# A change to a kernel

A Trainium2 kernel in raw Bass. Each change is traced through the code before it is run; then its result is given, and at the end why.

## The inputs

The reference program's inputs, by name, type and shape:

~~~text
x: float32 [32, 128, 256]
ctx_1024: float32 [32, 128, 256]
mask_BxS2_ik0: int32 [32, 128]
g_xattn: float32 [2]
g_ffn: float32 [2]
L0_ffn_W: float32 [256, 256]
L0_ffn_Wp: float32 [64, 256]
L0_ffn_bp: float32 [64]
L0_ffn_sim: float32 [64, 4]
L0_ffn_temp: float32 [1]
L0_ffn_Wd0: float32 [1, 256]
L0_ffn_Wu0: float32 [256, 1]
L0_ffn_Wd1: float32 [2, 256]
L0_ffn_Wu1: float32 [256, 2]
L0_ffn_Wd2: float32 [4, 256]
L0_ffn_Wu2: float32 [256, 4]
L0_ffn_Wd3: float32 [8, 256]
L0_ffn_Wu3: float32 [256, 8]
L1_xattn_Wq: float32 [256, 256]
L1_xattn_Wk: float32 [256, 256]
L1_xattn_Wv: float32 [256, 256]
L1_xattn_Wo: float32 [256, 256]
L1_ffn_router_w: float32 [256, 8]
L1_ffn_w_in: float32 [8, 256, 256]
L1_ffn_b_in: float32 [8, 256]
L1_ffn_w_out: float32 [8, 256, 256]
L1_ffn_b_out: float32 [8, 256]
~~~

## The kernel

This version passes the check below. Parts that the changes do not touch are left out, as marked.

~~~python
import math
from contextlib import ExitStack
import concourse.bass as bass
from concourse import mybir
F32 = mybir.dt.float32
F16 = mybir.dt.float16
U32 = mybir.dt.uint32
I32 = mybir.dt.int32
ALU = mybir.AluOpType
ACT = mybir.ActivationFunctionType
AX = mybir.AxisListType.X
BATCH, S, D = 32, 128, 256
KT = D // 128
NP = BATCH // 2
HEADS, HD = 16, 16
PROJ = 64
RANKS = (1, 2, 4, 8)
NA = len(RANKS)
RSUM = sum(RANKS)
SMALL = PROJ + RSUM + NA
NE = 8
PROBS = 2
TOP = 2
TOKENS = BATCH * S
BLK = 256
SUB = BLK // 128
CAP = TOKENS + BLK
TILES = (TOP * TOKENS + NE * (BLK - 1)) // BLK
# ... lines 29 to 34 stand in the diff
CLAMP_MAX = 4.605170185988092
C_BASE, C_K, C_V, C_Q, C_SMALL = 0, 256, 512, 768, 1024
C_ROUTER = C_SMALL + SMALL
WCOLS = C_ROUTER + NE
K_CAP, K_ID = 0, NE
K_TRI = K_ID + NE
K_THR = K_TRI + NE * NE
K_BLK = K_THR + NE * (TOKENS // 128)
EARLY, EARLY_PAIRS = 16, 12
STAGES = (8, EARLY_PAIRS, 14, NP)
PLANNED = EARLY + -(-(TILES - EARLY) // CHUNK) * CHUNK
KCOLS = K_BLK + PLANNED
def need(eng, sem, count):
    if count > 0:
        eng.wait_ge(sem, count)
def build(nc, x, ctx, mask, gates_in, temp, bp, sim, wall, wp, wu, wo, w_in, b_in, w_out, b_out, decay, eye, before,
          routing, y_rows_in, left_rows_in, out):
    st = ExitStack()
    with st:
        def sb(name, shape, dt=F32):
            return st.enter_context(nc.sbuf_tensor(name, shape, dt))
        def bank(name, dt=F32):
            return st.enter_context(nc.psum_tensor(name, [128, 512], dt))
        def sem(name):
            return st.enter_context(nc.semaphore(name))
        ident = sb("ident", [128, 128])
        ident16 = sb("ident16", [128, 128], F16)
        decay_t = sb("decay_t", [128, 128])
        w_hi = sb("w_hi", [128, KT, WCOLS], F16)
        w_lo = sb("w_lo", [128, KT, WCOLS], F16)
        wo_t = sb("wo_t", [128, KT, D])
        wu_f32 = sb("wu_f32", [128, D])
        wu_parts = sb("wu_parts", [128, D], F16)
        small_bias = sb("small_bias", [128, SMALL])
        gates_raw = sb("gates_raw", [128, 4])
        tanh_g = sb("tanh_g", [128, 4])
        mask_i = sb("mask_i", [128, BATCH], I32)
        keep_all = sb("keep_all", [128, BATCH])
        minus_half = sb("minus_half", [128, 8])
        adapter_id = sb("adapter_id", [128, 2, RSUM])
        adapter_wt = sb("adapter_wt", [128, 2, NA])
        wp_t = sb("wp_t", [PROJ, D])
        sim_t = sb("sim_t", [PROJ, NA])
        sim_sq = sb("sim_sq", [PROJ, NA])
        sim_inv = sb("sim_inv", [PROJ, NA])
        sim_n = sb("sim_n", [PROJ, NA])
        temp_t = sb("temp_t", [PROJ, 1])
        temp_e = sb("temp_e", [PROJ, 1])
        bp_col = sb("bp_col", [PROJ, 1])
        bp_wide = sb("bp_wide", [PROJ, 128])
        ones = sb("ones", [PROJ, 128])
        xs = sb("xs", [128, BATCH, D])
        route = sb("route", [128, KCOLS])
        before_t = sb("before_t", [128, 128], F16)
        ones16 = sb("ones16", [128, 128], F16)
        gate_all = sb("gate_all", [128, BATCH, TOP])
        rdiff = sb("rdiff", [128, BATCH, NE])
        picks = sb("picks", [128, BATCH * TOP, NE])
        y_rows = sb("y_rows", [128, NP, 2 * TOP])
        left_rows = sb("left_rows", [128, BLOCKS])
        zeros = sb("zeros", [128, WIDE])
        seen = sb("seen", [128, len(STAGES), NE])
        cuts = sb("cuts", [128, len(STAGES) + 1, NE])
        added = sb("added", [128, len(STAGES), NE])
        ahead = sb("ahead", [128, len(STAGES)])
        end = sb("end", [128, len(STAGES), NE])
        starts = sb("starts", [128, len(STAGES) * NE + 1])
        skip = sb("skip", [128, len(STAGES) * NE])
        capped = sb("capped", [128, 2 * NE + 1])
        used = sb("used", [128, 2, NE])
        caps = sb("caps", [128, NE])
        last_end = sb("last_end", [128, NE + 1])
        last_on = sb("last_on", [128, NE])
        early_room = sb("early_room", [128, 2 * NE * (2 * 128 * EARLY_PAIRS // BLK + NE) + EARLY * 3 * NE])
        row_sum = sb("row_sum", [128, PLANNED - EARLY])
        row_at = sb("row_at", [128, PLANNED - EARLY])
        last_sum = sb("last_sum", [128, PLANNED - EARLY])
        again = sb("again", [128, PLANNED - EARLY])
        is_again = sb("is_again", [128, TILES - EARLY, SUB])
        owner = sb("owner", [128, PLANNED - EARLY])
        table = sb("table", [1, len(LINES), PLANNED], I32)
        bout_t = sb("bout_t", [128, NE, D])
        def two(name, shape, dt=F32):
            return [sb(f"{name}{i}", shape, dt) for i in range(2)]
        win_hi = sb("win_hi", [128, NE, KT, D], F16)
        win_lo = sb("win_lo", [128, NE, KT, D], F16)
        wout_hi = sb("wout_hi", [128, NE, KT, D], F16)
        wout_lo = sb("wout_lo", [128, NE, KT, D], F16)
        w_stage = two("w_stage", [128, KT, D])
        bin_t = sb("bin_t", [128, NE, KT])
        outer, front, pairs = sb, ExitStack(), ExitStack()
        def sb(name, shape, dt=F32):
            return pairs.enter_context(nc.sbuf_tensor(name, shape, dt))
        def two(name, shape, dt=F32):
            return [sb(f"{name}{i}", shape, dt) for i in range(2)]
        def right(name, shape, dt=F32):
            return front.enter_context(nc.sbuf_tensor(name, shape, dt, side="right"))
        def right_two(name, shape, dt=F32):
            return [right(f"{name}{i}", shape, dt) for i in range(2)]
        LN = "ABCE"
        xn_e = [outer(f"xn_E{i}", [128, 2 * TOP, WIDE]) for i in range(2)]
        slot_u = [outer(f"slot_u{i}", [128, 2 * TOP], U32) for i in range(2)]
        xt_hi = {"E": sb("xt_hi_E", [128, KT, 256], F16)}
        xt_lo = {"E": sb("xt_lo_E", [128, KT, 256], F16)}
        stats = {"E": sb("stats_E", [128, 2, 6])}
        mv = {"E": two("mv_E", [128, 2, 2])}
        var = {"E": two("var_E", [128, 2])}
        rstd = {"E": two("rstd_E", [128, 2])}
        shift = {"E": two("shift_E", [128, 2])}
        parts = two("parts", [128, len(KINDS), KT, 256], F16)
        k_stack = two("k_stack", [128, 4, KT, 256], F16)
        q_blank = two("q_stack", [128, HEADS * 128])
        q_stack = [q[:, :].bitcast(F16).rearrange("p (h g k c) -> p h g k c", h=2, g=4, k=KT) for q in q_blank]
        v_wide = two("v_wide", [128, 2, 8, 4, HD])
        prob = [sb(f"prob{i}", [128, 4, 2, 128]) for i in range(PROBS)]
        av = sb("av", [128, KT, 2, 128])
        rl = sb("rl", [128, 2, NE])
        rmax = sb("rmax", [128, 2, 8])
        rindex = sb("rindex", [128, 2, 8], U32)
        both = sb("both", [128, 2, NE], F16)
        rank = two("rank", [128, 3, NE])
        pick_row = sb("pick_row", [128, 2, TOP, NE])
        w_f32 = right("w_f32", [128, KT, WCOLS])
        x_in = right_two("x_in", [128, 2, D])
        c_in = right_two("c_in", [128, 2, D])
        kv = right_two("kv", [128, 2, D])
        x1 = right_two("x1", [128, 2, D])
        moved = right("moved", [128, 2, D])
        ln_gain = right_two("ln_gain", [128, 2])
        for k in "ABC":
            stats[k] = right(f"stats_{k}", [128, 2, 6])
            mv[k] = right_two(f"mv_{k}", [128, 2, 2])
            var[k] = right_two(f"var_{k}", [128, 2])
            rstd[k] = right_two(f"rstd_{k}", [128, 2])
            shift[k] = right_two(f"shift_{k}", [128, 2])
        xn = {k: right(f"xn_{k}", [128, 2, D]) for k in "BC"}
        for k in "BC":
            xt_hi[k] = right(f"xt_hi_{k}", [128, KT, 256], F16)
            xt_lo[k] = right(f"xt_lo_{k}", [128, KT, 256], F16)
        ct_hi = right("ct_hi", [128, KT, 256], F16)
        ct_lo = right("ct_lo", [128, KT, 256], F16)
        small = right("small", [128, 2, SMALL])
        square = right("square", [128, 2, PROJ])
        norm2 = right("norm2", [128, 2])
        norm2c = right("norm2c", [128, 2])
        inv_norm = right("inv_norm", [128, 2])
        lg = right("lg", [128, 2, NA])
        lmax = right("lmax", [128, 2])
        ldiff = right("ldiff", [128, 2, NA])
        lsig = right("lsig", [128, 2, NA])
        lsig_n = right("lsig_n", [128, 2, NA])
        lrec = right("lrec", [128, 2, NA])
        lexp = right("lexp", [128, 2, NA])
        lsum = right("lsum", [128, 2])
        ltop = right("ltop", [128, 2])
        lcode = right("lcode", [128, 2, NA])
        lwin = right("lwin", [128, 2])
        picked = right("picked", [128, 2, RSUM])
        down = right("down", [128, 2, RSUM])
        down_g = right("down_g", [128, 2, RSUM])
        down_parts = right("down_parts", [128, 2, 128], F16)
        down_t = right("down_t", [128, 2, 128], F16)
        front.close()
        def several(name, n, shape, dt=F32):
            return [st.enter_context(nc.sbuf_tensor(f"{name}{i}", shape, dt, side="right")) for i in range(n)]
        xb = several("xb", XB, [128, SUB, WIDE])
        xb_hi = several("xb_hi", 2, [128, KT, BLK], F16)
        xb_lo = several("xb_lo", 2, [128, KT, BLK], F16)
        h_f32 = several("h_f32", 2, [128, KT, BLK])
        h_hi = several("h_hi", 2, [128, KT, BLK], F16)
        h_lo = several("h_lo", 2, [128, KT, BLK], F16)
# ... lines 206 to 211 stand in the diff
        rexp = outer("rexp", [128, BATCH, NE])
        rsum = outer("rsum", [128, BATCH])
        rinv = outer("rinv", [128, BATCH])
        pick_exp = outer("pick_exp", [128, BATCH, TOP, NE])
        top_exp = outer("top_exp", [128, BATCH, TOP])
        y_got = [outer(f"y_got{i}", [128, 2, TOP * D]) for i in range(PICK_BUFS)]
        result = [outer(f"result{i}", [128, 2, D]) for i in range(PICK_BUFS)]
        names = ["R", "T", "J", "F", "G", "S0", "S1", "O"]
        P = {n: bank(f"ps_{n}") for n in names}
        bank_r = P["R"][:, :].rearrange("p (b d) -> p b d", b=2)
        bank_t = P["T"][:, :].rearrange("p (k b s) -> p k b s", k=KT, b=2)
        bank_j = P["J"][:, :].rearrange("p (k c) -> p k c", k=2)
        bank_f = P["F"][:, :].rearrange("p (b d) -> p b d", b=2)
        bank_g = P["G"]
        g_small = bank_g[:, 0:2 * SMALL].rearrange("p (b c) -> p b c", b=2)
        g_down = bank_g[:, G_DOWN:G_DOWN + 128].bitcast(F16).rearrange("p (b s) -> p b s", b=2)
        g_logits = bank_g[:, G_LOGITS:G_LOGITS + 2 * NE].rearrange("p (b e) -> p b e", b=2)
        g_rank = bank_g[:, G_RANK:G_RANK + 3 * NE].rearrange("p (b e) -> p b e", b=3)
        bank_s = [P[f"S{i}"][:, :].rearrange("p (n h s) -> p n h s", n=2, h=2) for i in range(2)]
        bank_av = P["O"][:, :].rearrange("p (k b s) -> p k b s", k=KT, b=2)
        bank_o = P["O"][:, :].rearrange("p (b d) -> p b d", b=2)
        xb_banks = [P[n][:, :].rearrange("p (k s) -> p k s", k=KT) for n in ("R", "T")]
        hid_banks = [P[n][:, :].rearrange("p (k s) -> p k s", k=KT) for n in ("F", "S0")]
        y_banks = [P[n][:, :].rearrange("p (b d) -> p b d", b=SUB) for n in ("J", "S1")]
        s_gates = sem("gates_and_temperature_loaded")
        s_sim = sem("similarities_loaded")
        s_decay = sem("decay_loaded")
        s_ident = sem("identity_loaded")
        s_small_bias = sem("projection_bias_loaded")
        s_const = sem("constants_loaded")
        s_wkv = sem("key_value_weights_loaded")
        s_wrest = sem("small_query_weights_loaded")
        s_wbase = sem("base_weights_loaded")
        s_wo = sem("output_weights_loaded")
        s_wup = sem("adapter_ups_loaded")
        s_zero = sem("zeroed")
        s_iota = sem("iotas_made")
        s_set = sem("setup_vector_steps")
        s_set_p = sem("setup_pool_steps")
        s_set_t = sem("setup_products")
        s_set_a = sem("setup_scalar_steps")
        s_whi = sem("weights_hi_made")
        s_wlo = sem("weights_lo_made")
        s_x = [sem(f"x_loaded{i}") for i in range(2)]
        s_c = [sem(f"ctx_loaded{i}") for i in range(2)]
        s_stats = {k: sem(f"stats_{k}_made") for k in LN}
        s_aggr = {k: sem(f"mean_{k}_made") for k in LN}
        s_var = {k: sem(f"variance_{k}_made") for k in LN}
        s_rstd = {k: sem(f"rstd_{k}_made") for k in LN}
        s_shift = {k: sem(f"shift_{k}_made") for k in LN}
        s_xn = {k: sem(f"normed_{k}") for k in "ABCE"}
        s_kv = sem("ctx_squared")
        s_scan = sem("running_sum_made")
        s_gain = sem("gain_A_made")
        s_moved = sem("sum_weighted")
        s_x1 = sem("x1_made")
        s_t = {k: sem(f"transposed_{k}") for k in "BCET"}
        s_hi = {k: sem(f"transposed_{k}_hi_copied") for k in "BCET"}
        s_lo = {k: sem(f"transposed_{k}_lo_copied") for k in "BCET"}
        s_small = sem("small_product_made")
        s_base = sem("base_product_made")
        s_small_got = sem("small_products_copied")
        s_square = sem("projection_squared")
        s_norm = sem("norm_clamped")
        s_inv = sem("inverse_norm_made")
        s_b = sem("adapter_gate_steps")
        s_lsig = sem("adapter_sigmoids_made")
        s_down = sem("gated_downs_split")
        s_down_t = sem("gated_downs_transposed")
        s_down_got = sem("transposed_downs_copied")
        s_up = sem("ups_added")
        s_x2 = sem("x2_made")
        s_part = {k: sem(f"{k}_product_made") for k in "kqv"}
        s_part_hi = {k: sem(f"{k}_hi_copied") for k in "kq"}
        s_part_lo = {k: sem(f"{k}_lo_copied") for k in "kq"}
        s_v_wide = sem("values_spread")
        s_kept = {k: [sem(f"{k}_parts_stored{i}") for i in range(2)] for k in "kq"}
        s_stacked = {k: [sem(f"{k}_stacked{i}") for i in range(2)] for k in "kq"}
        s_score = [sem(f"scores_made{i}") for i in range(2)]
        s_prob = [sem(f"probabilities_made{i}") for i in range(2)]
        s_pv = sem("values_weighted")
        s_av = sem("attended_copied")
        s_o = sem("attention_projected")
        s_x3 = sem("x3_made")
        s_logits = sem("logits_made")
        s_logits_got = sem("logits_copied")
        s_e = sem("router_steps")
        s_both = sem("choices_made")
        s_rank = sem("ranks_made")
        s_r = sem("rank_steps")
        s_slot = sem("slots_made")
        s_y_col = sem("output_rows_written")
        s_scat = [sem(f"rows_scattered{i}") for i in range(2)]
        s_ew = [sem(f"expert_weights_loaded{i}") for i in range(2)]
        s_eb = sem("expert_biases_loaded")
        s_ew_hi = sem("expert_weights_hi_made")
        s_ew_lo = sem("expert_weights_lo_made")
        s_rsig = sem("router_sigmoids_made")
        s_gate = sem("gate_steps")
        s_plan = sem("plan_steps")
        s_seen = sem("counts_kept")
        s_pad = sem("padding_zeroed")
        s_spare = sem("spare_rows_zeroed")
        s_xb = [sem(f"block_loaded{i}") for i in range(XB)]
        s_xb_t = sem("block_transposed")
        s_xb_hi = sem("block_hi_copied")
        s_xb_lo = sem("block_lo_copied")
        s_h = sem("hidden_product_made")
        s_gelu = sem("gelu_made")
        s_h_hi = sem("hidden_hi_made")
        s_h_lo = sem("hidden_lo_made")
        s_y = sem("expert_product_made")
        s_y_row = sem("output_rows_taken")
        s_y_out = sem("expert_output_made")
        s_y_kept = [sem(f"expert_output_scattered{i}") for i in range(YB)]
        s_got = [sem(f"outputs_loaded{i}") for i in range(PICK_BUFS)]
        s_half = sem("first_choice_added")
        s_scaled = sem("second_choice_scaled")
        s_sum = sem("choices_summed")
        s_fin = sem("output_made")
        s_out = [sem(f"output_stored{i}") for i in range(PICK_BUFS)]
# ... lines 333 to 361 left out
        def _(sp):
# ... lines 363 to 406 left out
            def load_block(i):
# ... lines 408 to 420 left out
                sp.dma_start(xb[n][:, :, :], store_x[bass.ds(row_at(i, 0), BLK), :]
                             .rearrange("(b p) c -> p b c", b=SUB)).then_inc(s_xb[n], 16)
            def load_outputs(n):
# ... lines 424 to 426 left out
                if n == 0 or tiles_of(n) > tiles_of(n - 1):
                    for i in range(YB):
                        sp.wait_ge(s_y_kept[i], 16 * SUB * len(range(i, tiles_of(n), YB)))
# ... lines 430 to 439 left out
            zero_rows = zeros[:, :].unsqueeze(1).broadcast_to([128, SUB, WIDE])
            def zero_first(e):
                sp.dma_start(store_x[CAP * e:CAP * e + BLK, :].rearrange("(b p) c -> p b c", b=SUB), zero_rows)\
                    .then_inc(s_pad, 16)
            def zero_spare(i):
                at = NE * CAP + BLK * i
                sp.dma_start(store_x[at:at + BLK, :].rearrange("(b p) c -> p b c", b=SUB), zero_rows)\
# ... lines 447 to 579 left out
            stack_queries(11)
            load_x(15)
            load_ctx(15)
            stack_keys(12)
            keep_parts("q", 12)
            stack_queries(12)
            keep_parts("k", 13)
            keep_parts("k", 14)
            load_matrix(14)
            keep_parts("q", 13)
            stack_keys(13)
            stack_queries(13)
            load_biases()
            stack_keys(14)
            keep_parts("q", 14)
            keep_parts("k", 15)
            stack_queries(14)
            load_matrix(15)
            stack_keys(15)
            keep_parts("q", 15)
            load_block(0)
            load_block(1)
            stack_queries(15)
            for i in range(2, TILES):
                load_block(i)
                if i >= READ_AT:
                    load_outputs(i - READ_AT)
                    store_pair(i - READ_AT + 1 - PICK_BUFS)
            for n in range(TILES - READ_AT, NP):
                load_outputs(n)
                store_pair(n + 1 - PICK_BUFS)
            for n in range(NP + 1 - PICK_BUFS, NP):
                store_pair(n)
            for i in range(PICK_BUFS):
                sp.wait_ge(s_out[i], 16 * len(range(i, NP, PICK_BUFS)))
        @block.gpsimd
        def _(pool):
            def small_constants():
                pool.memset(minus_half[:, :], -0.5).then_inc(s_set_p, 1)
                at = 0
                for a, r in enumerate(RANKS):
                    pool.memset(adapter_id[:, :, at:at + r], float(NA - a)).then_inc(s_iota, 1)
                    pool.memset(adapter_wt[:, :, a:a + 1], float(NA - a)).then_inc(s_iota, 1)
                    at += r
                pool.memset(ones16[:, :], 1.0).then_inc(s_iota, 1)
                pool.wait_ge(s_set_p, 1)
            def inverse_root(k, p):
                q = p % 2
                pool.wait_ge(s_var[k], p + 1)
                pool.tensor_tensor(rstd[k][q][:, :], var[k][q][:, :], minus_half[:, 0:2], ALU.pow)\
                    .then_inc(s_rstd[k], 1)
            def inverse_norm(p):
                pool.wait_ge(s_norm, p + 1)
                pool.tensor_tensor(inv_norm[:, :], norm2c[:, :], minus_half[:, 0:2], ALU.pow).then_inc(s_inv, 1)
            def squared(p):
                q = p % 2
                pool.wait_ge(s_c[q], 16 * (p // 2 + 1))
                need(pool, s_scan, p - 1)
                pool.tensor_tensor(kv[q][:, :, :], c_in[q][:, :, :], c_in[q][:, :, :], ALU.mult).then_inc(s_kv, 1)
            def make_x1(p):
                q = p % 2
                for b in range(2):
                    pool.wait_ge(s_moved, 2 * p + b + 1)
                    pool.tensor_tensor(x1[q][:, b, :], moved[:, b, :], x_in[q][:, b, :], ALU.add).then_inc(s_x1, 1)
            def scatter(p, at):
                q = p % 2
                pool.wait_ge(s_slot, p + 1)
                pool.wait_ge(s_y_col, p + 1)
                if p == 0:
                    pool.wait_ge(s_pad, 16 * NE)
                pool.indirect_dma_start(store_x, bass.IndirectOffsetOnAxis(slot_u[q][:, at:at + 1], 0),
                                        xn_e[q][:, at, :], None).then_inc(s_scat[q], 16)
            def sum_choices(n):
                k = n % PICK_BUFS
                pool.wait_ge(s_half, 2 * n + 2)
                pool.wait_ge(s_scaled, n + 1)
                pool.tensor_tensor(result[k][:, 1, :], result[k][:, 1, :], y_got[k][:, 1, D:TOP * D], ALU.add)\
                    .then_inc(s_sum, 1)
            def keep_block(i, b):
                n = i % YB
# ... lines 660 to 665 stand in the diff
                pool.memset(v_wide[q][:, :, :, :, :], 0.0).then_inc(s_iota, 1)
            def similarity_roots():
                pool.wait_ge(s_set, 3)
                pool.tensor_tensor(sim_inv[:, :], sim_sq[:, :], minus_half[0:PROJ, 0:NA], ALU.pow).then_inc(s_set_p, 1)
            small_constants()
            blank_queries(0)
            inverse_root("A", 0)
            squared(0)
            squared(1)
            inverse_root("A", 1)
            make_x1(0)
            similarity_roots()
            inverse_root("B", 0)
            blank_values(0)
            blank_queries(1)
            blank_values(1)
            squared(2)
            inverse_norm(0)
            make_x1(1)
            inverse_root("A", 2)
            inverse_root("B", 1)
            inverse_root("C", 0)
            squared(3)
            make_x1(2)
            inverse_norm(1)
            inverse_root("A", 3)
            inverse_root("B", 2)
            inverse_root("C", 1)
            make_x1(3)
            squared(4)
            inverse_norm(2)
            inverse_root("A", 4)
            inverse_root("B", 3)
            inverse_root("C", 2)
            inverse_root("E", 0)
            make_x1(4)
            inverse_norm(3)
            inverse_root("B", 4)
            squared(5)
            inverse_root("C", 3)
            inverse_root("A", 5)
            inverse_root("E", 1)
            inverse_norm(4)
            make_x1(5)
            scatter(0, 3)
            squared(6)
            inverse_root("A", 6)
# ... lines 713 to 725 stand in the diff
            inverse_root("C", 5)
            inverse_root("A", 7)
            scatter(1, 0)
            inverse_root("E", 3)
            inverse_norm(6)
# ... lines 731 to 746 stand in the diff
            inverse_root("B", 8)
# ... lines 748 to 753 stand in the diff
            squared(10)
            inverse_root("A", 10)
# ... lines 756 to 763 stand in the diff
            make_x1(10)
            scatter(5, 3)
            inverse_root("A", 11)
            scatter(5, 2)
            inverse_root("B", 10)
# ... lines 769 to 774 stand in the diff
            inverse_norm(10)
            make_x1(11)
            scatter(6, 3)
            inverse_root("A", 12)
# ... lines 779 to 785 stand in the diff
            inverse_norm(11)
            squared(13)
# ... lines 788 to 797 stand in the diff
            inverse_norm(12)
            inverse_root("B", 13)
            scatter(8, 3)
            squared(14)
# ... lines 802 to 807 stand in the diff
            make_x1(14)
            scatter(9, 3)
            squared(15)
            inverse_root("A", 15)
# ... lines 812 to 879 stand in the diff
        def _(act):
            act.dma_start(ident[:, :], eye).then_inc(s_ident, 16)
            act.dma_start(decay_t[:, :], decay).then_inc(s_decay, 16)
            act.dma_start(gates_raw[:, :], gates_in.partition_broadcast(128)).then_inc(s_gates, 16)
            act.dma_start(temp_t[:, :], temp.partition_broadcast(PROJ)).then_inc(s_gates, 16)
            act.dma_start(sim_t[:, :], sim).then_inc(s_sim, 16)
            act.dma_start(bp_col[:, :], bp.rearrange("(p a) -> p a", a=1)).then_inc(s_sim, 16)
            act.dma_start(wp_t[:, :], wp).then_inc(s_sim, 16)
            act.dma_start(small_bias[:, 0:PROJ], bp.partition_broadcast(128)).then_inc(s_small_bias, 16)
            def gates_tanh():
                act.wait_ge(s_gates, 32)
                act.activation(tanh_g[:, :], gates_raw[:, :], ACT.Tanh).then_inc(s_set_a, 1)
            def temperature_exp():
                act.wait_ge(s_set, 1)
                act.activation(temp_e[:, :], temp_e[:, :], ACT.Exp).then_inc(s_set_a, 1)
            def weights_hi(loaded, c, n):
                act.wait_ge(loaded, 16)
                act.activation(w_hi[:, :, c:c + n], w_f32[:, :, c:c + n], ACT.Copy).then_inc(s_whi, 1)
            def hi(k, p, dst):
                act.wait_ge(s_t[k], p + 1)
                act.activation(dst.rearrange("p k (b s) -> p k b s", b=2), bank_t, ACT.Copy).then_inc(s_hi[k], 1)
            def normed(k, p, src, dst):
                q = p % 2
                act.wait_ge(s_shift[k], p + 1)
                for b in range(2):
                    act.activation(dst(b), src(b), ACT.Identity, bias=shift[k][q][:, b:b + 1],
                                   scale=rstd[k][q][:, b:b + 1]).then_inc(s_xn[k], 1)
            def gained(p):
                q = p % 2
                act.wait_ge(s_shift["A"], p + 1)
                need(act, s_x2, p - 1)
                for b in range(2):
                    act.activation(x1[q][:, b, :], x_in[q][:, b, :], ACT.Identity, bias=shift["A"][q][:, b:b + 1],
                                   scale=ln_gain[q][:, b:b + 1]).then_inc(s_xn["A"], 1)
            def normed_b(p):
                need(act, s_t["B"], p)
                normed("B", p, lambda b: x1[p % 2][:, b, :], lambda b: xn["B"][:, b, :])
            def normed_c(p):
                need(act, s_t["C"], p)
                normed("C", p, lambda b: xs[:, 2 * p + b, :], lambda b: xn["C"][:, b, :])
            def normed_e(p):
                need(act, s_scat[p % 2], 16 * 2 * TOP * (p // 2))
                normed("E", p, lambda b: xs[:, 2 * p + b:2 * p + b + 1, :].broadcast_to([128, TOP, D]),
                       lambda b: xn_e[p % 2][:, TOP * b:TOP * b + TOP, 0:D])
            def output_rows(p):
                need(act, s_scat[p % 2], 16 * 2 * TOP * (p // 2))
                if p == 0:
                    act.wait_ge(s_const, 16 * N_CONST)
                act.activation(xn_e[p % 2][:, :, D:WIDE], y_rows[:, p, :].unsqueeze(2), ACT.Copy).then_inc(s_y_col, 1)
            def hi_b(p):
                need(act, s_base, p)
                hi("B", p, xt_hi["B"][:, :, :])
            def hi_c(p):
                need(act, s_part["q"], p)
                hi("C", p, xt_hi["C"][:, :, :])
            def hi_e(p):
                need(act, s_logits, p)
                hi("E", p, xt_hi["E"][:, :, :])
            def hi_ctx(p):
                need(act, s_part["k"], p)
                need(act, s_part["v"], p)
                hi("T", p, ct_hi[:, :, :])
            def part_hi(k, p):
                q = p % 2
                act.wait_ge(s_part[k], p + 1)
                need(act, s_kept[k][q], 16 * (p // 2))
                act.activation(parts[q][:, 2 * "kq".index(k), :, :], bank_j, ACT.Copy).then_inc(s_part_hi[k], 1)
            def sigmoids(p, m, n):
                act.wait_ge(s_score[n], 4 * p + m + 1)
                need(act, s_pv, 4 * p + m + 1 - PROBS)
                act.activation(prob[m % PROBS][:, 2 * n:2 * n + 2, :, :], bank_s[n], ACT.Sigmoid,
                               scale=float(HD) ** -0.5).then_inc(s_prob[n], 1)
            def gate_sigmoids(p):
                act.wait_ge(s_b, len(B_ORDER) * p + B_ORDER.index("diff") + 1)
                act.activation(lsig[:, :, :], ldiff[:, :, :], ACT.Sigmoid).then_inc(s_lsig, 1)
                act.activation(lsig_n[:, :, :], ldiff[:, :, :], ACT.Sigmoid, scale=-1.0).then_inc(s_lsig, 1)
            def copy_down(p):
                act.wait_ge(s_down_t, p + 1)
                need(act, s_up, p)
# ... lines 959 to 1441 left out
        def _(pe):
# ... lines 1443 to 1588 left out
            def transpose_block(i):
# ... lines 1590 to 1594 left out
                for b in range(SUB):
# ... lines 1596 to 1624 left out
            def layer2(i, b):
# ... lines 1626 to 1639 left out
                if b == SUB - 1:
# ... lines 1641 to 2121 left out
            for i in range(6, TILES + 2):
# ... lines 2123 to 2127 left out
                for b in range(SUB):
                    layer2(i - 2, b)
        @block.vector
        def _(dve):
# ... lines 2132 to 2158 left out
            def variances(k, p):
                dve.wait_ge(s_aggr[k], 2 * p + 2)
                dve.tensor_scalar(var[k][p % 2][:, :], mv[k][p % 2][:, :, 1], LN_EPS, None, ALU.add)\
# ... lines 2162 to 2203 left out
            def copy_small(p):
                dve.wait_ge(s_small, p + 1)
                dve.tensor_tensor(small[:, :, :], g_small, small_bias[:, :].unsqueeze(1)
                                  .broadcast_to([128, 2, SMALL]), ALU.add).then_inc(s_small_got, 1)
            def squares(p):
                dve.wait_ge(s_small_got, p + 1)
                for b in range(2):
                    dve.tensor_tensor_reduce(square[:, b, :], small[:, b, 0:PROJ], small[:, b, 0:PROJ], 1.0, 0.0,
                                             ALU.mult, ALU.add, norm2[:, b:b + 1]).then_inc(s_square, 1)
# ... lines 2213 to 2248 left out
            def adapter_sum(p):
                b_step(p, "exp")
                dve.tensor_reduce(lsum[:, :], lexp[:, :, :], AX, ALU.add).then_inc(s_b, 1)
# ... lines 2252 to 2267 left out
            def make_x2(p):
                dve.wait_ge(s_up, p + 1)
                dve.scalar_tensor_tensor(out=xs[:, 2 * p:2 * p + 2, :], in0=bank_f, scalar=tanh_g[:, 2:3],
                                         in1=x1[p % 2][:, :, :], op0=ALU.mult, op1=ALU.add).then_inc(s_x2, 1)
            def make_x3(p):
                dve.wait_ge(s_o, p + 1)
                dve.scalar_tensor_tensor(out=xs[:, 2 * p:2 * p + 2, :], in0=bank_o, scalar=tanh_g[:, 1:2],
                                         in1=xs[:, 2 * p:2 * p + 2, :], op0=ALU.mult, op1=ALU.add).then_inc(s_x3, 1)
# ... lines 2276 to 2309 left out
            def router_both(p):
# ... lines 2311 to 2313 left out
                dve.tensor_tensor(both[:, :, :], picks4[:, :, 0, :], picks4[:, :, 1, :], ALU.add).then_inc(s_both, 1)
            def rank_rows(p):
# ... lines 2316 to 2318 left out
                dve.tensor_tensor(rank[p % 2][:, :, :], g_rank, so_far.broadcast_to([128, 3, NE]), ALU.add)\
# ... lines 2320 to 2328 left out
            def slots(p):
                dve.wait_ge(s_r, RANK_STEPS * p + 2)
                need(dve, s_scat[p % 2], 16 * 2 * TOP * (p // 2))
                with nc.allow_low_precision(reason="row numbers are whole"):
                    dve.tensor_reduce(slot_u[p % 2][:, :].rearrange("p (b k) -> p b k", b=2), pick_row[:, :, :, :], AX,
                                      ALU.add).then_inc(s_slot, 1)
            def const(c, n):
                return route[:, c:c + n]
            full_rows = const(K_THR, NE * (TOKENS // 128)).rearrange("p (e j u) -> p e j u", e=NE, u=SUB)[:, :, :, 0]
# ... lines 2338 to 2352 left out
            def early_plan():
# ... lines 2354 to 2365 left out
                step(dve.tensor_reduce(cuts[:, 1:k + 1, :], over[:, :, :, :], AX, ALU.add))
# ... lines 2367 to 2370 left out
                step(dve.tensor_reduce(ahead[:, 0:k], cuts[:, 0:k, :], AX, ALU.add))
                yield
                after(2)
                step(dve.scalar_tensor_tensor(out=stage_base(k), in0=over_stages(const(K_ID, NE), k), scalar=float(CAP // BLK),
                                              in1=cuts[:, 0:k, :], op0=ALU.mult, op1=ALU.add))
# ... lines 2376 to 2380 left out
                step(dve.tensor_reduce(end[:, 0:k, :], gained[:, :, :, :], AX, ALU.add))
# ... lines 2382 to 2385 left out
                step(dve.tensor_tensor(end[:, 0:k, :], end[:, 0:k, :], ahead[:, 0:k].unsqueeze(2).broadcast_to([128, k, NE]),
                                       ALU.add))
# ... lines 2388 to 2401 left out
                step(dve.tensor_reduce(row_sum[:, 0:n], passed[:, :, :], AX, ALU.add))
# ... lines 2403 to 2406 left out
                step(dve.tensor_tensor(row_sum[:, 0:n], row_sum[:, 0:n], const(K_BLK, n), ALU.add))
                yield
                step(dve.tensor_scalar(caps[:, :], const(K_CAP, NE), float(CAP), None, ALU.add))
# ... lines 2410 to 2421 left out
                step(dve.tensor_reduce(owner[:, 0:n], beyond[:, :, :], AX, ALU.add))
# ... lines 2423 to 2435 left out
                step(dve.tensor_tensor(cuts[:, 0, :], used[:, 0, :], used[:, 1, :], ALU.add))
                yield
            def final_plan():
# ... lines 2439 to 2451 left out
                step(dve.scalar_tensor_tensor(out=last_end[:, 0:NE], in0=seen[:, k - 1, :], scalar=float(BLK),
                                              in1=const(K_CAP, NE), op0=ALU.max, op1=ALU.add))
                yield
                after(1)
                step(dve.tensor_reduce(cuts[:, 1:, :], over[:, :, :, :], AX, ALU.add))
# ... lines 2457 to 2466 left out
                step(dve.tensor_reduce(ahead[:, :], cuts[:, 0:k, :], AX, ALU.add))
# ... lines 2468 to 2472 left out
                step(dve.scalar_tensor_tensor(out=stage_base(k), in0=over_stages(const(K_ID, NE), k), scalar=float(CAP // BLK),
                                              in1=cuts[:, 0:k, :], op0=ALU.mult, op1=ALU.add))
                yield
                after(8)
                step(dve.tensor_reduce(end[:, :, :], gained[:, :, :, :], AX, ALU.add))
# ... lines 2478 to 2481 left out
                step(dve.tensor_tensor(end[:, :, :], end[:, :, :], ahead[:, :].unsqueeze(2).broadcast_to([128, k, NE]), ALU.add))
# ... lines 2483 to 2493 left out
                step(dve.tensor_reduce(row_sum[:, :], passed[:, :, :], AX, ALU.add))
                yield
                after(16)
                step(dve.scalar_tensor_tensor(out=row_sum[:, :], in0=const(K_BLK, n), scalar=cuts[:, 0, 0:1],
                                              in1=row_sum[:, :], op0=ALU.add, op1=ALU.add))
# ... lines 2499 to 2511 left out
                step(dve.tensor_reduce(owner[:, :], beyond[:, :, :], AX, ALU.add))
                yield
                after(20)
                step(dve.tensor_reduce(last_sum[:, :], lasts[:, :, :], AX, ALU.add))
# ... lines 2516 to 2519 left out
                step(dve.tensor_scalar(last_sum[:, :], last_sum[:, :], last_end[:, 0:1], -float(BLK), ALU.add, ALU.add))
# ... lines 2521 to 2539 left out
                step(dve.tensor_tensor(is_again[:, :, :], left_rows[:, 0:SUB].unsqueeze(1).broadcast_to([128, late, SUB]),
                                       again[:, 0:late].unsqueeze(2).broadcast_to([128, late, SUB]), ALU.is_lt))
                yield
                after(30)
                step(dve.scalar_tensor_tensor(out=left_rows[:, SUB * EARLY:], in0=is_again[:, :, :].rearrange("p i b -> p (i b)"),
                                              scalar=float(AGAIN), in1=left_rows[:, SUB * EARLY:], op0=ALU.mult,
                                              op1=ALU.add))
                yield
            def choice_gates():
# ... lines 2549 to 2559 left out
                step(dve.tensor_reduce(rsum[:, :], rexp[:, :, :], AX, ALU.add))
# ... lines 2561 to 2568 left out
                step(dve.tensor_reduce(top_exp[:, :, :], pick_exp[:, :, :, :], AX, ALU.add))
# ... lines 2570 to 2583 left out
            def take_rows(i):
                n = i % YB
                dve.wait_ge(s_xb[i % XB], 16 * (i // XB + 1))
                if i >= YB:
                    dve.wait_ge(s_y_kept[n], 16 * SUB * (i // YB))
                if i == EARLY:
                    dve.wait_ge(s_plan, EARLY_STEPS + 1 + PLAN_STEPS)
                dve.tensor_tensor(y_row[n][:, :].unsqueeze(2), xb[i % XB][:, :, D:WIDE],
                                  left_rows[:, SUB * i:SUB * i + SUB].unsqueeze(2), ALU.max).then_inc(s_y_row, 1)
# ... lines 2593 to 2600 left out
            def add_bias(i):
# ... lines 2602 to 2604 left out
                if i >= YB:
                    dve.wait_ge(s_y_kept[n], 16 * SUB * (i // YB))
                dve.wait_ge(s_y, i + 1)
                dve.tensor_tensor(y_out[n][:, :, :], y_banks[side(i)], out_biases[:, bass.ds(at, D)].unsqueeze(1)
                                  .broadcast_to([128, SUB, D]), ALU.add).then_inc(s_y_out, 1)
            def add_first(n, b):
# ... lines 2611 to 2616 left out
                dve.scalar_tensor_tensor(out=result[k][:, b, :], in0=y_got[k][:, b, 0:D],
                                         scalar=gate_all[:, 2 * n + b, 0:1], in1=xs[:, 2 * n + b, :], op0=ALU.mult,
                                         op1=ALU.add).then_inc(s_half, 1)
            def add_second(n):
                k = n % PICK_BUFS
                dve.wait_ge(s_half, 2 * n + 1)
                dve.scalar_tensor_tensor(out=result[k][:, 0, :], in0=y_got[k][:, 0, D:TOP * D],
                                         scalar=gate_all[:, 2 * n, 1:2], in1=result[k][:, 0, :], op0=ALU.mult,
                                         op1=ALU.add).then_inc(s_fin, 1)
# ... lines 2626 to 2634 left out
            def scaled_similarities():
                dve.wait_ge(s_set_p, 2)
# ... lines 2637 to 3643 left out
def kernel(**inputs):
    import numpy as np
    import concourse.bacc as bacc
    from concourse.bass_utils import run_bass_kernel_spmd as run
# ... lines 3648 to 3684 left out
~~~

## The check

Each version is built for the chip and then run in the instruction-level simulator with its race detector on. The run must end, and the outputs must be finite and agree with the reference within bounds. A version can fail by a data race, a semaphore race, a deadlock, NaN or inf, wrong values, a read of memory that it has not written, or a refusal by the build. The simulator fills memory that was never written with NaN and refuses most reads of bytes that still belong to an earlier tile.

## Change 1, to the kernel above

~~~diff
--- before.py
+++ after.py
@@ -29,6 +29,7 @@
 BLOCKS = SUB * TILES
 SPARES = TILES - TOP * TOKENS // BLK
 LEFT = BLOCKS * 128
+PAUSE = 800
 XB, YB, CHUNK = 5, 5, 8
 WIDE = D + 1
 LN_EPS = 1e-5
@@ -206,6 +207,7 @@
         y_out = several("y_out", YB, [128, SUB, D])
         y_row = several("y_row", YB, [128, SUB], U32)
         pairs.close()
+        pause_t = outer("pause_t", [128, PAUSE])
         rsig = outer("rsig", [128, BATCH, NE])
         rsig_n = outer("rsig_n", [128, BATCH, NE])
         rrec = outer("rrec", [128, BATCH, NE])
@@ -660,6 +662,8 @@
                 pool.wait_ge(s_y_out, i + 1)
                 pool.indirect_dma_start(store_y, bass.IndirectOffsetOnAxis(y_row[n][:, b:b + 1], 0),
                                         y_out[n][:, b, :], None).then_inc(s_y_kept[n], 16)
+            def pause():
+                pool.memset(pause_t[:, :], 0.0)
             def blank_queries(q):
                 pool.memset(q_blank[q][:, :], 0.0).then_inc(s_iota, 1)
             def blank_values(q):
@@ -713,13 +717,16 @@
             inverse_root("B", 5)
             inverse_root("C", 4)
             scatter(0, 2)
+            pause()
             scatter(0, 0)
+            pause()
             scatter(0, 1)
             inverse_root("E", 2)
             squared(7)
             inverse_norm(5)
             make_x1(6)
             scatter(1, 3)
+            pause()
             scatter(1, 2)
             inverse_root("B", 6)
             scatter(1, 1)
@@ -731,16 +738,19 @@
             inverse_root("A", 8)
             make_x1(7)
             scatter(2, 3)
+            pause()
             scatter(2, 0)
             inverse_root("B", 7)
             inverse_root("C", 6)
             squared(8)
             scatter(2, 2)
+            pause()
             scatter(2, 1)
             inverse_root("E", 4)
             inverse_norm(7)
             make_x1(8)
             scatter(3, 3)
+            pause()
             scatter(3, 0)
             squared(9)
             inverse_root("A", 9)
@@ -748,6 +758,7 @@
             inverse_root("C", 7)
             inverse_root("E", 5)
             scatter(3, 2)
+            pause()
             scatter(3, 1)
             inverse_norm(8)
             make_x1(9)
@@ -756,8 +767,11 @@
             inverse_root("B", 9)
             inverse_root("C", 8)
             scatter(4, 3)
+            pause()
             scatter(4, 2)
+            pause()
             scatter(4, 0)
+            pause()
             scatter(4, 1)
             inverse_root("E", 6)
             inverse_norm(9)
@@ -769,6 +783,7 @@
             inverse_root("C", 9)
             squared(11)
             scatter(5, 0)
+            pause()
             scatter(5, 1)
             inverse_root("E", 7)
             squared(12)
@@ -779,7 +794,9 @@
             inverse_root("B", 11)
             inverse_root("C", 10)
             scatter(6, 2)
+            pause()
             scatter(6, 1)
+            pause()
             scatter(6, 0)
             inverse_root("E", 8)
             make_x1(12)
@@ -788,10 +805,12 @@
             inverse_root("A", 13)
             inverse_root("B", 12)
             scatter(7, 3)
+            pause()
             scatter(7, 1)
             inverse_root("C", 11)
             inverse_root("E", 9)
             scatter(7, 2)
+            pause()
             scatter(7, 0)
             make_x1(13)
             inverse_root("A", 14)
@@ -802,6 +821,7 @@
             scatter(8, 0)
             inverse_root("C", 12)
             scatter(8, 2)
+            pause()
             scatter(8, 1)
             inverse_root("E", 10)
             inverse_norm(13)
@@ -812,68 +832,110 @@
             inverse_root("B", 14)
             inverse_root("C", 13)
             scatter(9, 2)
+            pause()
             scatter(9, 0)
+            pause()
             scatter(9, 1)
             inverse_root("E", 11)
             inverse_norm(14)
             make_x1(15)
             scatter(10, 3)
+            pause()
             scatter(10, 1)
             inverse_root("B", 15)
             inverse_root("C", 14)
             scatter(10, 0)
+            pause()
             scatter(10, 2)
             inverse_root("E", 12)
             inverse_norm(15)
             scatter(11, 3)
             inverse_root("C", 15)
             scatter(11, 2)
+            pause()
             scatter(11, 1)
+            pause()
             scatter(11, 0)
+            pause()
             scatter(12, 3)
+            pause()
             scatter(12, 1)
             inverse_root("E", 13)
             scatter(12, 2)
+            pause()
             scatter(12, 0)
             inverse_root("E", 14)
             scatter(13, 3)
+            pause()
             scatter(13, 2)
+            pause()
             scatter(13, 0)
+            pause()
             scatter(13, 1)
             inverse_root("E", 15)
             scatter(14, 3)
+            pause()
             keep_block(0, 0)
+            pause()
             keep_block(0, 1)
+            pause()
             keep_block(1, 0)
+            pause()
             keep_block(1, 1)
+            pause()
             scatter(14, 0)
+            pause()
             scatter(15, 3)
+            pause()
             scatter(15, 0)
+            pause()
             keep_block(2, 0)
+            pause()
             keep_block(2, 1)
+            pause()
             scatter(14, 1)
+            pause()
             keep_block(3, 0)
+            pause()
             keep_block(3, 1)
+            pause()
             keep_block(4, 0)
+            pause()
             keep_block(4, 1)
+            pause()
             scatter(14, 2)
+            pause()
             keep_block(5, 0)
+            pause()
             keep_block(5, 1)
+            pause()
             keep_block(6, 0)
+            pause()
             keep_block(6, 1)
+            pause()
             scatter(15, 2)
+            pause()
             keep_block(7, 0)
+            pause()
             keep_block(7, 1)
+            pause()
             keep_block(8, 0)
+            pause()
             keep_block(8, 1)
+            pause()
             keep_block(9, 0)
+            pause()
             scatter(15, 1)
+            pause()
             keep_block(9, 1)
             for i in range(10, TILES):
-                for b in range(SUB):
-                    keep_block(i, b)
+                pause()
+                keep_block(i, 0)
                 if i >= ADD_AT - 2:
                     sum_choices(i - ADD_AT + 2)
+                else:
+                    pause()
+                keep_block(i, 1)
             for n in range(TILES + 2 - ADD_AT, NP):
                 sum_choices(n)
         @block.scalar
~~~

### Trace

1. The hunks, in order.
 - Constant `PAUSE = 800`.
 - `pause_t = outer("pause_t", [128, PAUSE])`, fp32, 3200 bytes per partition, allocated after `pairs.close()` and before `rsig`.
 - `def pause()`: `pool.memset(pause_t[:, :], 0.0)`, with no wait and no increment.
 - Pool schedule for pairs 0 to 15: `pause()` calls between many of the `scatter` calls, the first after `scatter(0, 2)`. Each touches only `pause_t`.
 - Pool schedule from `scatter(14, 3)`: `pause()` between scatters and `keep_block` calls. The order of scatters and keeps stays as it was.
 - Final loop for `i` from 10: `pause(); keep_block(i, 0)`, then `sum_choices` or another `pause()`, then `keep_block(i, 1)`. `sum_choices` moves ahead of the second scatter of block `i`.

2. Is the memset itself legal? The operand is a `[128, 800]` fp32 SBUF tile starting at a 4-byte multiple, written by GpSimd. The Trainium skill's GPSIMD page lists `memset` among that engine's operations, and its ban concerns PSUM only. The name `pause_t` is bound in `build` before the block functions run. Nothing reads `pause_t`, so uninitialised data is not a question. Legality closes.

3. Is there space? The new bytes belong to the late layout, which holds the `outer` tensors, the `several` tensors on the right and the late tensors from `rsig` on.
 - Large early parts: `xs` 32768, the four expert weight tensors 32768, `bout_t` 8192, `w_hi` and `w_lo` 8920, `xn_e` 8224, `w_stage` 4096. With the smaller tensors the left side comes to about 115,000 bytes, with `LINES` not printed.
 - Right side: `xb` 5 x 2056 = 10280, `y_out` 10240, `xb_hi`, `xb_lo`, `h_hi`, `h_lo` 8192, `h_f32` 4096, `y_row` 40, together 32848.
 - Late tensors without `y_got` and `result`: about 6700. Each `PICK_BUFS` buffer adds 4096 + 2048 = 6144.

 Against about 208 KiB usable, roughly 58,000 bytes remain before those buffers, so 3200 more fits unless `PICK_BUFS` is 9 or more. Its value is left out, so no exact total can be formed. No refusal is shown.

4. Which bytes are `pause_t`? `outer` is the first `sb`, which enters tensors on `st`. The second `sb` enters them on `pairs`. `xn_e` and `slot_u` are the last left-side `outer` tensors before `xt_hi = {"E": sb("xt_hi_E", ...)}`, the first tensor of `pairs`. `pairs.close()` then leaves every `pairs` context, and a tensor is deallocated when its context exits. The next left-side allocation is `pause_t`, so it starts where `xt_hi_E` started. Counted from there:
 - `xt_hi_E`: 2 x 256 x 2 = 1024 bytes, 0 to 1023.
 - `xt_lo_E`: 1024 to 2047.
 - `stats_E`: 48 bytes from 2048.
 - `mv_E0/1` of 16 bytes each, and `var_E0/1`, `rstd_E0/1`, `shift_E0/1` of 8 bytes each, end at 2176 unpadded. Padding each to 32 bytes would end them at 2368.
 - `parts0`, from there past 3200.

 So a 3200-byte `pause_t` covers the whole E working set and the first part of `parts0`. These Python objects stay in use: closing `pairs` happens while the layout is being built, not at run time. The aliasing is sound only for late users whose accesses are ordered after the last accesses of the `pairs` tensors whose bytes they cover.

5. When does the first memset run? Pool order is `inverse_root("E", 1)`, `inverse_norm(4)`, `make_x1(5)`, `scatter(0, 3)`, `squared(6)`, `inverse_root("A", 6)`, `inverse_root("B", 5)`, `inverse_root("C", 4)`, `scatter(0, 2)`, `pause()`. This is pair 0's scatter, with 15 pairs still to pass through the E stage. The waits behind it are `pool.wait_ge(s_slot, p + 1)` and `pool.wait_ge(s_y_col, p + 1)` with p = 0, plus the padding wait `s_pad >= 16 * NE`. The root waits reach `s_var["E"] >= 2`.

6. Could those waits order it against users of `xt_hi_E`? For pair 1 the Scalar engine runs `hi_e(1)`: `need(act, s_logits, 1)` and `act.wait_ge(s_t["E"], 2)`, then an ACTIVATE into `xt_hi["E"]`. The first `pause()` has no wait on `s_hi["E"]`, and ACT has no wait on any increment from `pause()`, since it makes none. `s_slot >= 1` is raised by pair 0's `slots`. These waits alone do not order Scalar's write and Pool's memset of the same 1024 bytes; orders passed on through other engines are not followed here. The PE lines that read these tensors for the logits are left out.

7. Does a neighbouring Pool result suffer too? `inverse_root("E", 1)` writes `rstd["E"][1]` and increments `s_rstd["E"]`. `normed_e(1)` on Scalar then reads `scale=rstd[k][q][:, b:b + 1]` after `s_shift["E"] >= 2`, for both values of `b`. The memset over the same bytes follows on Pool, and the increment `s_xn["E"]` of `normed_e(1)` is not waited on directly between the root and the pause. If some pause comes before such a read, a zero scale could reach `xn_e`, giving wrong values. `var["E"]`, written by the Vector engine's `variances("E", p)`, and `parts[0]`, written by `part_hi("k", p)` for even p, may have a gap of this kind at some pause.

8. A middle and a last trip. The `pause()` after `scatter(7, 3)` comes before `inverse_root("E", 9)`, so stage E of pair 9 onward is still ahead. Later, `pause()` runs after `scatter(13, 3)` with `inverse_root("E", 15)` still to come. Around block keeps the memset may fall after the last E access, but that does not help the earlier calls. The overlap recurs over most of the run.

9. Do the memsets harm one another? Several unordered writes of zero to `pause_t` come from one engine. Elementwise work keeps Q7 core k on partitions 16k to 16k+15, each core finishes its share of one instruction before starting its share of the next, and no result is read. For the values written this closes; whether the race detector accepts unordered writes of one engine stays open.

10. The final loop. With `n = i - ADD_AT + 2`, `sum_choices(n)` waits for `s_half >= 2n + 2` and `s_scaled >= n + 1` before `keep_block(i, 1)` is issued. Could that close a cycle? `load_outputs` waits for all scatters of `tiles_of(n)` blocks, and the add steps follow those loads. `ADD_AT`, `READ_AT`, `tiles_of` and the Vector engine's loop are left out, so whether block `i` itself is needed cannot be decided. No deadlock is shown. At i = 38 `keep_block(38, 1)` is still issued after the sum, so every keep is present.

11. Weighing. The unordered memset over live `xt_hi_E`, `rstd_E` and `parts0` is present on every schedule as an access pair without a semaphore path, and starts at pair 0. Wrong values are a consequence that depends on timing and would be reported after the race. The reordered sum remains an undecided minor risk, and space looks sufficient. The forecast is a data race, met first between Pool's first `pause()` and the E-stage accesses of Scalar or Vector.

Verdict before the run: it fails with a data race (chance of passing: 3 in 100).

### Result

The version failed with a data race.

~~~text
RaceCondition: Single-core race (core 0)
WRITE(pause_t) without proper synchronization with prior op READ(parts0) that updates k_parts_stored0 to 48, but this WRITE only waited on k_parts_stored0 >= 32. The prior op is SDMA packets on HWDGE queue of SP (qSPDynamicHW) engines 0,1,2,3,4,5,6,7,8,9,10,11,12,13,14,15 (#96 on engine 0).
Prior Instruction I-201 :  SP DMACopy wait:S[k_lo_copied]>=5 out=[dt.float16@parts_scratch0_set:[[512, 128], [65536, 2], [1, 512]]] in=[dt.float16@parts0_set:[[2048, 128], [512, 2], [1, 512]]] queue=qSPDynamicHW mode=Copy oob_is_err=True cce_op=AluOpType.bypass single_packet=False ant_dge_precooked=True  update:S[k_parts_stored0]+=16
Current Instruction I-1074 :  PL Memset out=[dt.float32@pause_t_set:[[800, 128], [1, 800]]] mode=Const constant=0 
~~~

## Trying a fix

Step 4 found this placement fault: `pause_t` reaches `parts0`. The message adds the SP store of `parts0` that brings `k_parts_stored0` to 48, while the memset is ordered only behind 32. A repair needs bytes outside `pairs`; that layout is nearly full, so a smaller tile is cleared four times.

~~~diff
--- before.py
+++ after.py
@@ -136,4 +136,5 @@
         xn_e = [outer(f"xn_E{i}", [128, 2 * TOP, WIDE]) for i in range(2)]
         slot_u = [outer(f"slot_u{i}", [128, 2 * TOP], U32) for i in range(2)]
+        pause_t = outer("pause_t", [128, PAUSE // 4], F16)
         xt_hi = {"E": sb("xt_hi_E", [128, KT, 256], F16)}
         xt_lo = {"E": sb("xt_lo_E", [128, KT, 256], F16)}
@@ -208,5 +209,4 @@
         y_row = several("y_row", YB, [128, SUB], U32)
         pairs.close()
-        pause_t = outer("pause_t", [128, PAUSE])
         rsig = outer("rsig", [128, BATCH, NE])
         rsig_n = outer("rsig_n", [128, BATCH, NE])
@@ -663,6 +663,10 @@
                 pool.indirect_dma_start(store_y, bass.IndirectOffsetOnAxis(y_row[n][:, b:b + 1], 0),
                                         y_out[n][:, b, :], None).then_inc(s_y_kept[n], 16)
+            paused = []
             def pause():
-                pool.memset(pause_t[:, :], 0.0)
+                for part in range(4):
+                    pool.wait_ge(s_set_p, 2 + len(paused))
+                    pool.memset(pause_t[:, :], 0.0).then_inc(s_set_p, 1)
+                    paused.append(part)
             def blank_queries(q):
                 pool.memset(q_blank[q][:, :], 0.0).then_inc(s_iota, 1)
~~~

`pause_t` now precedes `pairs` and shares bytes with no live tensor, and late left tensors keep their old overlap with `pairs`. The repeated writes are chained through `s_set_p`, which stands at 2 before the first pause; the printed Vector wait asks for 2, so later increments follow those it counts. A left-out use of `s_set_p`, the 400 added bytes, or a cycle through the earlier `sum_choices` could still fail. Chance of passing: 82 in 100.

The patched version passed the check.

The run confirms that `pause_t` outside `pairs` cures the fault, and that the build and the moved `sum_choices` pass; the patched version was not run on a chip. The chain on `s_set_p` may be more order than needed: it was not tested alone. Each pause gives up its single fp32 memset for four F16 ones of 200 elements. "That layout is nearly full" rests on the left-out `LINES` and `KINDS` and stays unproven.

## Why change 1 failed

The rule is in the code's allocation contexts: closing `pairs` frees addresses while the layout is built and orders nothing at run time. Where another engine or a DMA uses an old tensor whose bytes the new one covers, waits must order those accesses against the new tensor's. Before the change no tensor that Pool wrote during the pair phase was allocated after `pairs.close()`.

A chip could be harmed too (not run): zeros can land in `parts0` before the DMA has read it, and the Trainium skill's DMA page gives only the full completion count as proof that a DMA is done.

The trace in hindsight. Step 4 decided it; its offsets 1024, 2048, 2176 and 2368 recount correctly.

Step 11 is false in "met first between Pool's first `pause()` and the E-stage accesses of Scalar or Vector": the reported partner is SP's DMA read. Step 7 had named `parts[0]` only through Scalar's `part_hi`, not through that DMA.

Steps 6 and 7 rest on direct waits; orders passed on through left-out lines were not followed. Step 3's space doubt was settled when the build reached the simulator. Step 10's doubt is settled by the patched version, which keeps the change's final loop and ran to its end. Step 9 was not put to the test, since the patched version makes each memset wait for the one before.

To carry over. When a scratch tensor is added after an allocation stack is closed, count which earlier tensors its bytes cover, and check that waits (or, on its own engine, an explicit drain), not only its place in its own engine's queue, order its accesses against those of the covered tensors by its own engine, by other engines and by DMAs, reads included.
